# A change to a kernel

A Trainium2 kernel in Tile. Each change is traced through the code before it is run; then its result is given, and at the end why.

## The reference

~~~python
import numpy as np
import jax
import jax.numpy as jnp
def _softmax(x, axis=-1):
    return jax.nn.softmax(x, axis=axis)
def _gelu(x):
    return jax.nn.gelu(x, approximate=True)
def _silu(x):
    return jax.nn.silu(x)
def _sigmoid(x):
    return jax.nn.sigmoid(x)
def _layernorm(x, axis=-1, eps=1e-05):
    m = jnp.mean(x, axis=axis, keepdims=True)
    v = jnp.var(x, axis=axis, keepdims=True)
    return (x - m) / jnp.sqrt(v + eps)
def _scatter_add(tgt, idx, src, axis=0):
    return tgt.at[idx].add(src)
def _segment_sum(src, seg, n):
    return jax.ops.segment_sum(src, seg, n)
kernel_name = 'mk_gnn_ffn_d1_gnn_r8_6ed4af'
def setup_inputs(seed: int=0):
    np.random.seed(seed)
    _w = jnp.asarray
    def _rec_inputs():
        import jax
        import jax.numpy as jnp
        _gk = jax.random.key(seed)
        x = -0.0003713 + 1 * jax.random.normal(jax.random.fold_in(_gk, 1), (6250, 256), jnp.float32)
        _s = jax.random.randint(jax.random.fold_in(_gk, 2), (100000,), 0, 6250, jnp.int32)
        _d = jax.random.randint(jax.random.fold_in(_gk, 3), (100000,), 0, 6250, jnp.int32)
        _loop = jnp.arange(6250, dtype=jnp.int32)
        src = jnp.concatenate([_s, _d, _loop])
        dst = jnp.concatenate([_d, _s, _loop])
        _o = jnp.argsort(dst, stable=True)
        src = src[_o]
        dst = dst[_o]
        return (x, src, dst)
    x, src, dst = _rec_inputs()
    def _L0_gnn_setup():
        import jax, jax.numpy as jnp
        import numpy as np
        N = 6250
        E = 50000
        IN_DIM = 256
        H = 8
        D = 32
        LN_EPS = 1e-05
        key = jax.random.key(seed)
        k_x, k_e, k_w, k_a = jax.random.split(key, 4)
        x = jax.random.normal(k_x, (N, IN_DIM), dtype=jnp.float32)
        edge_index = jax.random.randint(k_e, (2, E), 0, N, dtype=jnp.int32)
        w_lim = np.sqrt(6.0 / (IN_DIM + H * D)) * np.sqrt(2.0)
        W = jax.random.uniform(k_w, (IN_DIM, H * D), minval=-w_lim, maxval=w_lim, dtype=jnp.float32)
        a_lim = np.sqrt(6.0 / (2 * D + 1))
        k_as, k_ad = jax.random.split(k_a)
        a_src = jnp.broadcast_to(jax.random.uniform(k_as, (1, D), minval=-a_lim, maxval=a_lim, dtype=jnp.float32), (H, D)).copy()
        a_dst = jnp.broadcast_to(jax.random.uniform(k_ad, (1, D), minval=-a_lim, maxval=a_lim, dtype=jnp.float32), (H, D)).copy()
        gamma = jnp.ones((H * D,), dtype=jnp.float32)
        beta = jnp.zeros((H * D,), dtype=jnp.float32)
        return {'x': x, 'edge_index': edge_index, 'W': W, 'a_src': a_src, 'a_dst': a_dst, 'gamma': gamma, 'beta': beta}
    _L0_gnn_all = _L0_gnn_setup()
    _L0_gnn_in = {k: v for k, v in _L0_gnn_all.items() if k in ('W', 'a_src', 'a_dst', 'gamma', 'beta')}
    del _L0_gnn_all
    def _L0_ffn_setup():
        import jax, jax.numpy as jnp
        import numpy as np
        B, S, H, F, E, K = (8, 512, 256, 512, 16, 2)
        EPS = 1e-05
        key = jax.random.key(seed)
        ks = jax.random.split(key, 9)
        sc = 0.02
        return {'x': jax.random.normal(ks[0], (B, S, H), dtype=jnp.float32), 'gate_w': jax.random.normal(ks[1], (H, E), dtype=jnp.float32) * sc, 'gate_b': jnp.zeros((E,), dtype=jnp.float32), 'w1': jax.random.normal(ks[2], (E, H, F), dtype=jnp.float32) * sc, 'b1': jnp.zeros((E, F), dtype=jnp.float32), 'w2': jax.random.normal(ks[3], (E, F, H), dtype=jnp.float32) * sc, 'b2': jnp.zeros((E, H), dtype=jnp.float32), 'gamma': jnp.ones((H,), dtype=jnp.float32), 'beta': jnp.zeros((H,), dtype=jnp.float32)}
    _L0_ffn_all = _L0_ffn_setup()
    _L0_ffn_in = {k: v for k, v in _L0_ffn_all.items() if k in ('gate_w', 'gate_b', 'w1', 'b1', 'w2', 'b2', 'gamma', 'beta')}
    del _L0_ffn_all
    return {'x': x, 'src': src, 'dst': dst, 'L0_gnn_W': _L0_gnn_in['W'], 'L0_gnn_a_src': _L0_gnn_in['a_src'], 'L0_gnn_a_dst': _L0_gnn_in['a_dst'], 'L0_gnn_gamma': _L0_gnn_in['gamma'], 'L0_gnn_beta': _L0_gnn_in['beta'], 'L0_ffn_gate_w': _L0_ffn_in['gate_w'], 'L0_ffn_gate_b': _L0_ffn_in['gate_b'], 'L0_ffn_w1': _L0_ffn_in['w1'], 'L0_ffn_b1': _L0_ffn_in['b1'], 'L0_ffn_w2': _L0_ffn_in['w2'], 'L0_ffn_b2': _L0_ffn_in['b2'], 'L0_ffn_gamma': _L0_ffn_in['gamma'], 'L0_ffn_beta': _L0_ffn_in['beta']}
def reference(x, src, dst, L0_gnn_W, L0_gnn_a_src, L0_gnn_a_dst, L0_gnn_gamma, L0_gnn_beta, L0_ffn_gate_w, L0_ffn_gate_b, L0_ffn_w1, L0_ffn_b1, L0_ffn_w2, L0_ffn_b2, L0_ffn_gamma, L0_ffn_beta):
    import jax
    import jax.numpy as jnp
    def _L0_gnn_ref(x, edge_index, W, a_src, a_dst, gamma, beta):
        import jax, jax.numpy as jnp
        import numpy as np
        N = 6250
        E = 50000
        IN_DIM = 256
        H = 8
        D = 32
        LN_EPS = 1e-05
        n = x.shape[0]
        src, dst = (edge_index[0], edge_index[1])
        hh = (x @ W).reshape(n, H, D)
        s_src = jnp.einsum('nhd,hd->nh', hh, a_src)
        s_dst = jnp.einsum('nhd,hd->nh', hh, a_dst)
        scores = jax.nn.leaky_relu(s_src[src] + s_dst[dst], negative_slope=0.2)
        m = jax.ops.segment_max(scores, dst, num_segments=n)
        e = jnp.exp(scores - m[dst])
        denom = jax.ops.segment_sum(e, dst, num_segments=n)
        alpha = e / denom[dst]
        msgs = hh[src] * alpha[:, :, None]
        out = jax.ops.segment_sum(msgs, dst, num_segments=n).reshape(n, H * D)
        out = out + x
        mu = jnp.mean(out, axis=-1, keepdims=True)
        var = jnp.mean(jnp.square(out - mu), axis=-1, keepdims=True)
        out = (out - mu) / jnp.sqrt(var + LN_EPS) * gamma + beta
        return jax.nn.elu(out)
    def _L0_ffn_ref(x, gate_w, gate_b, w1, b1, w2, b2, gamma, beta):
        import jax, jax.numpy as jnp
        import numpy as np
        B, S, H, F, E, K = (8, 512, 256, 512, 16, 2)
        EPS = 1e-05
        gate_logits = x @ gate_w + gate_b
        topk_vals, topk_idx = jax.lax.top_k(gate_logits, K)
        topk_w = jax.nn.softmax(topk_vals, axis=-1)
        h = jax.nn.relu(jnp.einsum('bsh,ehf->bsef', x, w1) + b1)
        expert_out = jnp.einsum('bsef,efh->bseh', h, w2) + b2
        sel = jnp.take_along_axis(expert_out, topk_idx[:, :, :, None], axis=2)
        moe = jnp.sum(topk_w[..., None] * sel, axis=2)
        y = x + moe
        mu = jnp.mean(y, axis=-1, keepdims=True)
        var = jnp.var(y, axis=-1, keepdims=True)
        return (y - mu) / jnp.sqrt(var + EPS) * gamma + beta
    edge_index = jnp.stack([src, dst])
    x = x + _L0_gnn_ref(_layernorm(x, axis=-1), edge_index, L0_gnn_W, L0_gnn_a_src, L0_gnn_a_dst, L0_gnn_gamma, L0_gnn_beta)
    x = x + _L0_ffn_ref(_layernorm(x, axis=-1)[None], L0_ffn_gate_w, L0_ffn_gate_b, L0_ffn_w1, L0_ffn_b1, L0_ffn_w2, L0_ffn_b2, L0_ffn_gamma, L0_ffn_beta)[0]
    return x
_drawn_inputs = setup_inputs
def setup_inputs(seed=0):
    import zlib
    import numpy as np
    out = dict(_drawn_inputs(seed))
    spreads = {'L0_gnn_gamma': (1.0, 0.2),
     'L0_gnn_beta': (0.0, 0.1),
     'L0_ffn_gate_b': (0.0, 0.318),
     'L0_ffn_b1': (0.0, 0.8),
     'L0_ffn_b2': (0.0, 0.296),
     'L0_ffn_gamma': (1.0, 0.2),
     'L0_ffn_beta': (0.0, 0.1)}
    factors = {}
    for name, (base, spread) in spreads.items():
        noise = np.random.default_rng([zlib.crc32(name.encode()), seed]).standard_normal(out[name].shape)
        drawn = base * np.exp(spread * noise) if base else spread * noise
        out[name] = jnp.asarray(drawn.astype(out[name].dtype))
    for name, factor in factors.items():
        out[name] = (out[name] * factor).astype(out[name].dtype)
    return out
~~~

## The kernel

This version passes the check below. Parts that the changes do not touch are left out, as marked.

~~~python
from collections import deque
from contextlib import ExitStack
import concourse.bass as bass
import concourse.tile as tile
from concourse import mybir
from concourse.bass import ds
from concourse.masks import make_identity
from concourse._compat import with_exitstack
F32 = mybir.dt.float32
BF16 = mybir.dt.bfloat16
U8 = mybir.dt.uint8
I32 = mybir.dt.int32
U32 = mybir.dt.uint32
AF = mybir.ActivationFunctionType
ALU = mybir.AluOpType
AX = mybir.AxisListType
ET = mybir.EngineType
P = 128
EPS = 1e-5
BIG = 1e30
LARGE = 40.0
CT = 31
GROUPS = (8, 8, 8, 7)
LAG = 3
SLACK = 24
ROUNDS = ((14,), (26,), (35,), (43,), (49,))
# ... lines 27 to 47 left out
):
    nc = tc.nc
    nc.scalar.preload_act_table_set("natural_log_exp_and_others")
    N, C = x.shape
    NE = src.shape[0]
    H, D = a_src.shape
    E, _, F = w1.shape
    KC = C // P
    FC = F // P
    NB = -(-N // P)
    LAST = N - (NB - 1) * P
    CE = CT * P
    NK = -(-NE // CE)
    NT = NK * CT
    PADN = N
    D1 = D + 1
    RA = H * D1
    R = RA + 2 * H
    S3 = 3 * 2 * H
    TR = -(-NT // P)
    DUMP = (NB + 1) * P
    ends = [r[-1] for r in ROUNDS]
    begins = [0] + ends[:-1]
    PAGES = [2 * (hi - lo) + E - 1 for lo, hi in zip(begins, ends)]
    parts = []
    for r, cuts in enumerate(ROUNDS):
        lo, done = begins[r], 0
        for hi in cuts:
            n = PAGES[r] if hi == cuts[-1] else max(0, 2 * (hi - begins[r]) - E + 1)
            parts.append((lo, hi, r, hi == cuts[-1], n - done))
            lo, done = hi, n
    assert max(PAGES) <= P
    assert LAST < P and N % P and NE > (NK - 1) * CE and ends[-1] == NB
    const = ctx.enter_context(tc.tile_pool(name="const", bufs=1))
    dram = ctx.enter_context(tc.tile_pool(name="dram", bufs=1, space=bass.MemoryType.DRAM))
    table = dram.tile([NB * P, R], F32, name="table")
    stab = dram.tile([NB * P, H], F32, name="stab")
    abd = dram.tile([(NB + 1) * P, S3], BF16, name="abd")
    dlb = dram.tile([TR * P, P], U8, name="dlb")
    b1d = dram.tile([E, P, FC], F32, name="b1d")
    accd = dram.tile([(NB + 2) * P, RA], F32, name="accd")
    xg = [dram.tile([n * P, C], F32, name=f"xg{r}") for r, n in enumerate(PAGES)]
    yg = [dram.tile([n * P, C], F32, name=f"yg{r}") for r, n in enumerate(PAGES)]
    ident = const.tile([P, P], F32, name="ident")
    make_identity(nc, ident)
    ones = const.tile([P, P], F32, name="ones")
    nc.vector.memset(ones, 1.0)
    irow = const.tile([P, P], F32, name="irow")
    nc.gpsimd.iota(irow, pattern=[[1, P]], base=0, channel_multiplier=0, allow_small_or_imprecise_dtypes=True)
    imp = const.tile([P, P], F32, name="imp")
    nc.gpsimd.iota(imp, pattern=[[1, P]], base=0, channel_multiplier=-1, allow_small_or_imprecise_dtypes=True)
    nodes = const.tile([P, NB], F32, name="nodes")
    nc.gpsimd.iota(nodes, pattern=[[P, NB]], base=0, channel_multiplier=1, allow_small_or_imprecise_dtypes=True)
    eps = const.tile([P, 1], F32, name="eps")
    nc.vector.memset(eps, EPS)
    src_sb = const.tile([P, NT + 1], I32, name="src_sb")
    dl = const.tile([P, NT], F32, name="dl")
    base_i = const.tile([1, NK], I32, name="base_i")
    base_w = const.tile([1, NK], I32, name="base_w")
    down = const.tile([P, NK], F32, name="down")
    flag = const.tile([1, 1], I32, name="flag")
# ... lines 109 to 123 left out
    hxp = ctx.enter_context(tc.tile_pool(name="hxp", bufs=4))
    prep = ctx.enter_context(ExitStack())
    ed = prep.enter_context(tc.tile_pool(name="ed", bufs=1))
    dst_i = ed.tile([P, NT], I32, name="dst_i")
# ... lines 128 to 130 left out
    xs = ed.tile([P, NB, C], F32, name="xs")
    nc.vector.memset(xs[:, NB - 1, :], 0.0)
    batches = []
    while not batches or batches[-1][1] < NB:
        i = batches[-1][1] if batches else 0
        batches.append((i, min(NB, i + (2, 6, 8)[min(2, len(batches))])))
    for i, j in batches:
        n = min(j, NB - 1) - i
        if n:
            nc.sync.dma_start(xs[:, i : i + n, :], x[i * P : (i + n) * P, :].rearrange("(i p) c -> p i c", p=P))
    nc.sync.dma_start(xs[:LAST, NB - 1, :], x[(NB - 1) * P : N, :])
    wx = ed.tile([P, KC, C + 2 * H], F32, name="wx")
    nc.scalar.dma_start(wx[:, :, :C], W.rearrange("(k p) c -> p k c", p=P))
    abr = []
    for j, a in enumerate((a_src, a_dst)):
        ab = ed.tile([P, C], F32, name=f"ab{j}")
        nc.scalar.dma_start(ab, a.rearrange("h d -> (h d)").partition_broadcast(P))
        abr.append(ab)
    nc.sync.dma_start(base_i[:, : NK - 1], dst[0 : (NK - 1) * CE].rearrange("(k e) -> e k", e=CE)[0:1, :])
    nc.sync.dma_start(base_i[:, NK - 1 :], dst[(NK - 1) * CE : (NK - 1) * CE + 1].rearrange("(k e) -> e k", e=1))
    edge_list(nc.sync, dst_i, dst)
    edge_list(nc.sync, src_sb, src)
    def row_of(ap, n, name):
        t = const.tile([P, n], F32, name=name)
        nc.sync.dma_start(t, ap.partition_broadcast(P))
        return t
    gg = row_of(g_gamma, C, "gg")
# ... lines 158 to 161 left out
    gw = const.tile([P, KC, E], F32, name="gw")
    nc.sync.dma_start(gw, gate_w.rearrange("(k p) e -> p k e", p=P))
    rest = const.tile([P, NB, C], F32, name="rest")
    mv2 = const.tile([P, NB, 2], F32, name="mv2")
    rstd = const.tile([P, NB], F32, name="rstd")
    def stats(pool, rows, mv):
        s6 = pool.tile([P, 6], F32, name="s6")
        nc.vector.bn_stats(s6, rows)
        nc.vector.bn_aggr(mv, s6)
    def inv_std(dest, var):
        nc.scalar.activation(dest, var, AF.Ln, bias=eps)
        nc.scalar.activation(dest, dest, AF.Exp, scale=-0.5)
    def gather(k, g0, n):
        hx = hxp.tile([P, n, R], F32, name="hx")
        for g in range(n):
            c = k * CT + g0 + g
            t = nc.gpsimd.indirect_dma_start(
                out=hx[:, g, :],
                out_offset=None,
                in_=table[:, :],
                in_offset=bass.IndirectOffsetOnAxis(ap=src_sb[:, c : c + 1], axis=0),
            )
        return hx, t
    sd = ed.tile([P, NB, 2 * H], F32, name="sd")
    ss, sdt = sd[:, :, :H], sd[:, :, H:]
    top = ed.tile([P, 2 * H], F32, name="top")
    with tc.tile_pool(name="a1", bufs=1) as a1, tc.tile_pool(name="a3", bufs=3) as a3, tc.tile_pool(
        name="aps", bufs=4, space=bass.MemoryType.PSUM
    ) as aps:
        for j, ab in enumerate(abr):
            for k in range(KC):
                pr = a3.tile([P, C], F32, name="wa")
# ... lines 194 to 197 left out
        pc = aps.tile([P, C + 2 * H], F32, name="ph")
# ... lines 199 to 202 left out
        low = a1.tile([P, NB], F32, name="low")
        valid = a1.tile([P, 1], F32, name="valid")
        nc.vector.tensor_scalar(valid, nodes[:, NB - 1 : NB], float(N), None, op0=ALU.is_lt)
        st = a1.tile([P, NB, 2], F32, name="st")
        hrs = []
        for i in range(6):
            hr = a1.tile([P, R], F32, name=f"hr{i}")
            nc.vector.memset(hr[:, :RA], 1.0)
            hrs.append(hr)
        def windows():
            base_f = a1.tile([1, NK], F32, name="base_f")
            nc.vector.tensor_copy(base_f, base_i)
            bb = aps.tile([P, NK], F32, name="pxt")
            nc.tensor.matmul(bb, lhsT=ones[:1, :], rhs=base_f, start=True, stop=True)
            base_b = a1.tile([P, NK], F32, name="base_b")
# ... lines 218 to 220 left out
            d3 = dl.rearrange("p (k g) -> p k g", g=CT)
            nc.vector.tensor_tensor(d3, d3, base_b[:, :, None].to_broadcast([P, NK, CT]), ALU.subtract)
            dlt = a1.tile([P, TR, P], U8, name="dlt")
            for i in range(TR):
                n = min(P, NT - i * P)
                pt = aps.tile([P, P], F32, name="pxt")
                nc.tensor.transpose(pt[:n, :], dl[:, i * P : i * P + n], ident)
                nc.scalar.copy(dlt[:n, i, :], pt[:n, :])
                nc.sync.dma_start(dlb[i * P : i * P + n, :], dlt[:n, i, :])
            b1r = a1.tile([E, F], F32, name="b1r")
            nc.scalar.dma_start(b1r, b1)
            b1t = a1.tile([P, E, FC], F32, name="b1t")
            for f in range(FC):
                pt = aps.tile([P, E], F32, name="pxt")
# ... lines 235 to 237 left out
            two = a1.tile([P, 2], F32, name="two")
            nc.vector.tensor_reduce(two[:, 0:1], dl, AX.X, ALU.max)
            nc.vector.tensor_reduce(two[:, 1:2], dl, AX.X, ALU.min)
            nc.vector.tensor_scalar(two[:, 1:2], two[:, 1:2], -1.0, float(P - 1), op0=ALU.mult, op1=ALU.add)
            pw = aps.tile([2, P], F32, name="pxt")
            nc.tensor.transpose(pw, two, ident)
            far = a1.tile([2, 1], F32, name="far")
            nc.vector.tensor_reduce(far, pw, AX.X, ALU.max)
            pf_ = a1.tile([1, 2], F32, name="pf_")
            pp = aps.tile([1, 2], F32, name="ph")
# ... lines 248 to 250 left out
        for q, (i0, i1) in enumerate(batches):
# ... lines 252 to 257 left out
            for b in range(i0, i1):
                pt = aps.tile([P, KC, P], F32, name="pxt")
                for k in range(KC):
                    nc.tensor.transpose(pt[:, k, :], xs[:, b, k * P : (k + 1) * P], ident)
                xt = a3.tile([P, KC, P], F32, name="xt")
                nc.scalar.copy(xt, pt)
                ph = aps.tile([P, C + 2 * H], F32, name="ph")
# ... lines 265 to 281 left out
        for n in GROUPS[:2]:
            early.append(gather(0, sum(GROUPS[: len(early)]), n))
        ext = a1.tile([P, 2 * H], F32, name="ext")
        nc.vector.tensor_reduce(ext[:, :H], ss.rearrange("p b h -> p h b"), AX.X, ALU.max)
        nc.vector.tensor_reduce(ext[:, H:], ss.rearrange("p b h -> p h b"), AX.X, ALU.min)
        nc.vector.tensor_scalar_mul(ext[:, H:], ext[:, H:], -1.0)
        pe = aps.tile([2 * H, P], F32, name="pxt")
        nc.tensor.transpose(pe, ext, ident)
        ex = a1.tile([2 * H, 1], F32, name="ex")
        nc.vector.tensor_reduce(ex, pe, AX.X, ALU.max)
        pb = aps.tile([P, 2 * H], F32, name="ph")
        nc.tensor.matmul(
# ... lines 294 to 296 left out
        tmp = a1.tile([P, NB, H], F32, name="tmp")
        m_ = a1.tile([P, NB, H], F32, name="m_")
        abt = a1.tile([P, NB, 2 * H], F32, name="abt")
# ... lines 300 to 304 left out
        ab3 = a1.tile([P, NB, 3, 2 * H], BF16, name="ab3")
# ... lines 306 to 312 left out
        nil = a1.tile([P, RA], F32, name="nil")
        nc.vector.memset(nil, 0.0)
        nib = a1.tile([P, S3], BF16, name="nib")
        nc.vector.memset(nib, 0.0)
        nc.sync.dma_start(abd[NB * P :, :], nib)
        nc.sync.dma_start(accd[(NB - 1) * P : NB * P, :], nil)
        bad = a1.tile([1, 3 * NK], F32, name="bad")
        nc.vector.memset(bad, -1.0)
        nc.vector.tensor_scalar_add(bad[:, 0:2], pf_, -float(P - 1))
        nc.vector.tensor_copy(bad[:, 2:3], base_f[:, 0:1])
        nc.vector.tensor_scalar(bad[:, 3:4], base_f[:, NK - 1 :], -1.0, float(N - P), op0=ALU.mult, op1=ALU.add)
        nc.vector.tensor_reduce(bad[:, 4:5], top[:1, :], AX.X, ALU.max)
        nc.vector.tensor_scalar_add(bad[:, 4:5], bad[:, 4:5], -LARGE)
        step = bad[:, NK : 2 * NK - 1]
# ... lines 327 to 332 left out
        need = a1.tile([1, NK], F32, name="need")
        nc.vector.memset(need, 0.0)
        for b in range(NB):
            k = min(NK - 1, int((P * (b + 1) + SLACK) * NE / (N * CE)))
            when.setdefault(k, []).append(b)
            if k < NK - 1:
                nc.vector.memset(need[:, k + 1 : k + 2], float(P * (b + 1)))
        late = a1.tile([1, NK], F32, name="late")
        nc.vector.tensor_sub(late, need, base_f)
        worst = a1.tile([1, 2], F32, name="worst")
        nc.vector.tensor_reduce(worst[:, 0:1], bad, AX.X, ALU.max)
        nc.vector.tensor_reduce(worst[:, 1:2], late, AX.X, ALU.max)
        nc.vector.tensor_max(worst[:, 0:1], worst[:, 0:1], worst[:, 1:2])
        nc.vector.tensor_scalar(worst[:, 0:1], worst[:, 0:1], 0.0, None, op0=ALU.is_gt)
        nc.vector.tensor_copy(flag, worst[:, 0:1])
        keep = a1.tile([1, NK], F32, name="keep")
# ... lines 349 to 351 left out
    def load(ap, lo_, hi_, engines=mybir.ALL_ENGINES, after=()):
        with ExitStack() as order:
            for i in after:
                order.enter_context(tc.issue_after(i.ins))
            return nc.values_load(ap, engines=engines, min_val=lo_, max_val=hi_)
    with tc.If(load(flag[:, 0:1], 0, 1) > 0):
        with tc.tile_pool(name="m1", bufs=1) as m1, tc.tile_pool(name="m2", bufs=2) as m2, tc.tile_pool(
            name="mps", bufs=1, space=bass.MemoryType.PSUM
        ) as mps:
            ext2 = m1.tile([P, 2, NK], F32, name="ext2")
            dst_f = m1.tile([P, NT + 1], F32, name="dst_f")
            nc.vector.memset(dst_f[:, NT:], float(N - 1))
            nc.vector.tensor_copy(dst_f[:, :NT], dst_i)
            low = m1.tile([P, 1], F32, name="low")
            nc.vector.tensor_scalar(low, nodes[:, NB - 1 : NB], float(N) - 0.5, -BIG, op0=ALU.is_gt, op1=ALU.mult)
            sl = m1.tile([P, H], F32, name="sl")
            nc.vector.tensor_scalar(sl, ss[:, NB - 1, :], low, None, op0=ALU.add)
            nc.sync.dma_start(stab[: (NB - 1) * P, :].rearrange("(b p) h -> p b h", p=P), ss[:, : NB - 1, :])
            nc.sync.dma_start(stab[(NB - 1) * P :, :], sl)
            d3 = dst_f[:, :NT].rearrange("p (k g) -> p k g", g=CT)
            nc.vector.tensor_reduce(ext2[:, 0, :], d3, AX.X, ALU.min)
            nc.vector.tensor_reduce(ext2[:, 1, :], d3, AX.X, ALU.max)
            lim = m1.tile([P, 2], F32, name="lim")
            nc.gpsimd.iota(lim[:, 0:1], pattern=[[0, 1]], base=0, channel_multiplier=P, allow_small_or_imprecise_dtypes=True)
            nc.vector.tensor_scalar_add(lim[:, 1:2], lim[:, 0:1], float(P - 1))
            cond = m1.tile([P, NK], F32, name="cond")
            both = []
            for j, op in enumerate((ALU.min, ALU.max)):
                pk = mps.tile([NK, P], F32, name="pk")
                nc.tensor.transpose(pk, ext2[:, j, :], ident)
                col = m1.tile([NK, 1], F32, name=f"col{j}")
                nc.vector.tensor_reduce(col, pk, AX.X, op)
                pr = mps.tile([P, NK], F32, name="pr")
                nc.tensor.transpose(pr, col.to_broadcast([NK, P]), ident[:NK, :NK])
                row = m1.tile([P, NK], F32, name=f"row{j}")
                nc.vector.tensor_copy(row, pr)
# ... lines 388 to 390 left out
            rng = m1.tile([P, 2], F32, name="rng")
            seq = m1.tile([P, NK], F32, name="seq")
            nc.gpsimd.iota(seq, pattern=[[CT, NK]], base=CT, channel_multiplier=0, allow_small_or_imprecise_dtypes=True)
            inv = m1.tile([P, NK], F32, name="inv")
            nc.vector.tensor_scalar(inv, seq, -1.0, float(NT + CT), op0=ALU.mult, op1=ALU.add)
            nc.vector.tensor_mul(seq, seq, cond)
            nc.vector.tensor_mul(inv, inv, cond)
            nc.vector.tensor_reduce(rng[:, 1:2], seq, AX.X, ALU.max)
            nc.vector.tensor_reduce(rng[:, 0:1], inv, AX.X, ALU.max)
            nc.vector.tensor_scalar(rng[:, 0:1], rng[:, 0:1], -1.0, float(NT), op0=ALU.mult, op1=ALU.add)
            nc.vector.tensor_tensor(rng[:, 0:1], rng[:, 0:1], rng[:, 1:2], ALU.min)
            lims = []
            for j in range(2):
                pr = mps.tile([1, P], F32, name="pk")
                nc.tensor.transpose(pr, rng[:, j : j + 1], ident)
                t = m1.tile([1, P], I32, name=f"lims{j}")
                nc.vector.tensor_copy(t, pr)
                lims.append(t)
            def tile_of(b, t):
                idx = m2.tile([P, 1], I32, name="midx")
                nc.vector.tensor_copy(idx, src_sb[:, ds(t, 1)])
                dc = m2.tile([P, 1], F32, name="mdc")
                nc.vector.tensor_scalar_add(dc, dst_f[:, ds(t, 1)], -float(P * b))
                got = []
                for j, ap in enumerate((table, stab)):
                    g = m2.tile([P, (R, H)[j]], F32, name=f"mg{j}")
# ... lines 417 to 425 left out
            for b in range(NB):
                t0 = load(lims[0][:, b : b + 1], 0, NT, after=done)
                t1 = load(lims[1][:, b : b + 1], 0, NT, after=done)
                cur = m1.tile([P, H], F32, name="cur")
                nc.vector.memset(cur, -BIG)
                with tc.For_i(t0, t1, 1) as t:
                    dc, hx, gs = tile_of(b, t)
                    pd = mps.tile([P, P], F32, name="pk")
                    nc.tensor.transpose(pd, dc.to_broadcast([P, P]), ident)
                    off = m2.tile([P, P], F32, name="off")
                    nc.vector.tensor_scalar(off, pd, nodes[:, 0:1], -BIG, op0=ALU.not_equal, op1=ALU.mult)
                    ps = mps.tile([P, H, P], F32, name="ps")
                    for h in range(H):
                        nc.tensor.transpose(ps[:, h, :], gs[:, h : h + 1].to_broadcast([P, P]), ident)
                    sc = m2.tile([P, H, P], F32, name="sc")
                    nc.vector.tensor_tensor(sc, ps, off[:, None, :].to_broadcast([P, H, P]), ALU.add)
                    red = m2.tile([P, H], F32, name="red")
                    nc.vector.tensor_reduce(red, sc, AX.X, ALU.max)
                    nc.vector.tensor_max(cur, cur, red)
                sh = m1.tile([P, H], F32, name="sh")
                nc.vector.tensor_add(sh, cur, sdt[:, b, :])
                nc.vector.scalar_tensor_tensor(sh, sh, 0.2, sh, op0=ALU.mult, op1=ALU.max)
                abg = m1.tile([P, 2 * H], F32, name="abg")
                nc.vector.tensor_sub(abg[:, :H], sdt[:, b, :], sh)
                nc.vector.scalar_tensor_tensor(abg[:, H:], sdt[:, b, :], 0.2, sh, op0=ALU.mult, op1=ALU.subtract)
                tot = m1.tile([P, RA], F32, name="tot")
                nc.vector.memset(tot, 0.0)
                with tc.For_i(t0, t1, 1) as t:
                    dc, hx, gs = tile_of(b, t)
                    oh = m2.tile([P, P], F32, name="moh")
                    nc.vector.tensor_scalar(oh, irow, dc, None, op0=ALU.is_equal)
                    pd = mps.tile([P, P], F32, name="pk")
                    nc.tensor.transpose(pd, oh, ident)
                    ohT = m2.tile([P, P], F32, name="mohT")
                    nc.vector.tensor_copy(ohT, pd)
                    pm = mps.tile([P, 2 * H], F32, name="pr")
                    nc.tensor.matmul(pm, lhsT=ohT, rhs=abg, start=True, stop=True)
                    uv = m2.tile([P, 2 * H], F32, name="muv")
# ... lines 464 to 469 left out
                    nc.vector.tensor_tensor(
                        rows, rows, uv[:, :H].unsqueeze(2).to_broadcast([P, H, D1]), ALU.mult
                    )
                    pa = mps.tile([P, RA], F32, name="pa")
                    nc.tensor.matmul(pa, lhsT=oh, rhs=hx[:, :RA], start=True, stop=True)
                    nc.vector.tensor_add(tot, tot, pa)
                done = (nc.sync.dma_start(accd[b * P : (b + 1) * P, :], tot),)
    prep.close()
    late = ctx.enter_context(tc.tile_pool(name="late", bufs=1))
    v8 = late.tile([P, NB, 8], F32, name="v8")
    i8 = late.tile([P, NB, 8], U32, name="i8")
    nc.vector.tensor_scalar_add(fb, fb, -1.0)
    pos = [late.tile([P, NB], I32, name=f"pos{k}") for k in range(2)]
    gate = [late.tile([P, NB], F32, name=f"gate{k}") for k in range(2)]
    owner = [late.tile([1, p[-1]], I32, name=f"owner{i}") for i, p in enumerate(parts)]
    page = [late.tile([1, p[-1]], I32, name=f"page{i}") for i, p in enumerate(parts)]
    gives = late.tile([P, NB, E + 2], F32, name="gives")
    b2r = late.tile([E + 2, C], F32, name="b2r")
    nc.vector.memset(b2r, 1.0)
    nc.sync.dma_start(b2r[:E, :], b2)
    nc.sync.dma_start(b2r[E : E + 1, :], f_beta.rearrange("(a c) -> a c", a=1))
    tri = late.tile([P, P], F32, name="tri")
    nc.vector.tensor_scalar(tri, irow, nodes[:, 0:1], None, op0=ALU.is_gt)
    count = late.tile([P, E], F32, name="count")
    edge = late.tile([P, E], F32, name="edge")
    here = late.tile([P, E], F32, name="here")
    opened = late.tile([P, 1], F32, name="opened")
    whose = late.tile([P, 1], F32, name="whose")
    full_at = late.tile([P, 1], F32, name="full_at")
    was_due = late.tile([P, 1], F32, name="was_due")
    ahead = late.tile([P, 1], F32, name="ahead")
    nc.vector.tensor_scalar(ahead, nodes[:, 0:1], float(P), float(P), op0=ALU.mult, op1=ALU.add)
    first_row = late.tile([P, 1], F32, name="first_row")
    nc.vector.tensor_scalar_mul(first_row, nodes[:, 0:1], float(P))
    with tc.tile_pool(name="w2", bufs=2) as w2_, tc.tile_pool(name="w3", bufs=3) as w3_, tc.tile_pool(
        name="rt", bufs=1
    ) as rt, tc.tile_pool(name="e2", bufs=2) as e2, tc.tile_pool(
        name="wk", bufs=1, space=bass.MemoryType.PSUM
    ) as wk, tc.tile_pool(name="wps", bufs=2, space=bass.MemoryType.PSUM) as wps:
        along = wk.tile([P, P + 1], F32, name="along")
        nc.vector.tensor_copy(along[:, :P], irow)
        nc.vector.tensor_copy(along[:, P:], nodes[:, 0:1])
        zero = w2_.tile([P, C], F32, name="zero", bufs=1)
        nc.vector.memset(zero, 0.0)
        ZR = 8
        def clear(r):
            for t in range(0, PAGES[r], ZR):
                n = min(ZR, PAGES[r] - t)
                nc.sync.dma_start(
                    xg[r][t * P : (t + n) * P, :].rearrange("(p j) c -> p j c", p=P),
                    zero[:, None, :].to_broadcast([P, n, C]),
                )
        def node_block(b):
            n = P if b < NB - 1 else LAST
            a = w2_.tile([P, RA], F32, name="a")
            nc.sync.dma_start(a, accd[b * P : (b + 1) * P, :])
            xb = w2_.tile([P, C], F32, name="xb")
            if n < P:
                nc.vector.memset(xb, 0.0)
            nc.sync.dma_start(xb[:n], x[b * P : b * P + n, :])
            den = w2_.tile([P, H], F32, name="den")
            ar = a.rearrange("p (h d) -> p h d", h=H)
            nc.vector.tensor_scalar_max(den, ar[:, :, D], 1e-30)
            nc.vector.reciprocal(den, den)
            z = w2_.tile([P, C], F32, name="z")
            nc.vector.tensor_tensor(
                z.rearrange("p (h d) -> p h d", h=H),
                ar[:, :, :D],
                den[:, :, None].to_broadcast([P, H, D]),
                ALU.mult,
            )
            nc.vector.scalar_tensor_tensor(z, xb, rstd[:, b : b + 1], z, op0=ALU.mult, op1=ALU.add)
            mv = w2_.tile([P, 2], F32, name="mv")
            stats(w2_, z, mv)
            inv_std(mv[:, 1:2], mv[:, 1:2])
            nc.vector.scalar_tensor_tensor(z, z, mv[:, 0:1], gg, op0=ALU.subtract, op1=ALU.mult)
            nc.vector.scalar_tensor_tensor(z, z, mv[:, 1:2], gb, op0=ALU.mult, op1=ALU.add)
            neg = w2_.tile([P, C], F32, name="neg")
            nc.scalar.activation(neg, z, AF.Exp)
            nc.vector.scalar_tensor_tensor(xb, z, 0.0, xb, op0=ALU.max, op1=ALU.add)
            nc.vector.scalar_tensor_tensor(xb, neg, 1.0, xb, op0=ALU.min, op1=ALU.add)
            mv = mv2[:, b, :]
            stats(w2_, xb, mv)
            inv_std(mv[:, 1:2], mv[:, 1:2])
            y = w2_.tile([P, C], F32, name="y")
            nc.vector.tensor_scalar(y, xb, mv[:, 0:1], mv[:, 1:2], op0=ALU.subtract, op1=ALU.mult)
            nc.vector.tensor_add(rest[:, b, :], xb, fb)
            pt = wk.tile([P, KC, P], F32, name="pt")
            for k in range(KC):
                nc.tensor.transpose(pt[:, k, :], y[:, k * P : (k + 1) * P], ident)
            yt = w2_.tile([P, KC, P], F32, name="yt")
            nc.scalar.copy(yt, pt)
            pl = wk.tile([P, E], F32, name="pt")
            for k in range(KC):
                nc.tensor.matmul(pl, lhsT=yt[:, k, :], rhs=gw[:, k, :], start=(k == 0), stop=(k == KC - 1))
            lg = w2_.tile([P, E], F32, name="lg")
            nc.vector.tensor_add(lg, pl, gtb)
            nc.vector.max(v8[:, b, :], lg)
            nc.vector.max_index(i8[:, b, :], v8[:, b, :], lg)
        def routing(i):
# ... lines 570 to 572 left out
            ex2 = rt.tile([P, nb], F32, name="ex2")
# ... lines 574 to 579 left out
            ids = rt.tile([P, nb, 2], F32, name="ids")
            nc.vector.tensor_copy(ids, i8[:, lo:hi, :2])
            sel = []
            for k in range(2):
                t = rt.tile([P, nb, E], F32, name=f"sel{k}")
                nc.vector.tensor_tensor(
                    t,
                    irow[:, None, :E].to_broadcast([P, nb, E]),
                    ids[:, :, k : k + 1].to_broadcast([P, nb, E]),
                    ALU.is_equal,
                )
                sel.append(t)
            cnt = rt.tile([P, nb, E], F32, name="cnt")
            nc.vector.tensor_add(cnt, sel[0], sel[1])
            if hi == NB:
                valid = rt.tile([P, 1], F32, name="valid")
# ... lines 596 to 598 left out
            half = rt.tile([P, nb, E], F32, name="tot0")
            for t, k, g in ((gs, 0, g0), (half, 1, g1)):
                nc.vector.tensor_tensor(t, sel[k], g.unsqueeze(2).to_broadcast([P, nb, E]), ALU.mult)
            nc.vector.tensor_add(gs, gs, half)
            nc.vector.tensor_scalar_mul(gives[:, lo:hi, E], mv2[:, lo:hi, 1], -1.0)
# ... lines 604 to 606 left out
            place = rt.tile([P, nb, E], F32, name="place")
            own = rt.tile([P, nb, E], F32, name="own")
            tot = [rt.tile([P, nb, E], F32, name=f"tot{k}") for k in range(2)]
            flat = cnt.rearrange("p b e -> p (b e)")
            for t, m in ((place, tri), (own, ones)):
                pk = wk.tile([P, nb * E], F32, name="pt")
# ... lines 613 to 627 left out
            else:
                nc.vector.tensor_tensor(place, place, count[:, None, :].to_broadcast([P, nb, E]), ALU.add)
            nc.vector.tensor_add(count, count, incl[:, nb - 1, :])
            over = rt.tile([P, E], F32, name="over")
            nc.vector.tensor_sub(over, count, edge)
            mult = rt.tile([P, nb], F32, name="mult")
            nc.vector.tensor_scalar_mul(mult, irow[:, :nb], float(P))
            gtm = rt.tile([P, E, nb], F32, name="gtm")
            nc.vector.tensor_tensor(
                gtm,
                over.unsqueeze(2).to_broadcast([P, E, nb]),
                mult[:, None, :].to_broadcast([P, E, nb]),
                ALU.is_gt,
            )
            ets = [rt.tile([P, E], F32, name=f"ets{k}") for k in range(2)]
            nt = rt.tile([P, E], F32, name="nt")
# ... lines 644 to 652 left out
            there = rt.tile([P, E], F32, name="there")
            nc.vector.tensor_sub(there, tiles_to, nt)
            nc.vector.scalar_tensor_tensor(there, there, float(P), edge, op0=ALU.mult, op1=ALU.subtract)
            if begin:
                nc.vector.tensor_tensor(place, place, there[:, None, :].to_broadcast([P, nb, E]), ALU.add)
            else:
                jump = rt.tile([P, E], F32, name="jump")
                nc.vector.tensor_sub(jump, there, here)
                beyond = rt.tile([P, nb, E], F32, name="tot0")
                nc.vector.tensor_tensor(beyond, place, edge[:, None, :].to_broadcast([P, nb, E]), ALU.is_ge)
                nc.vector.tensor_tensor(beyond, beyond, jump[:, None, :].to_broadcast([P, nb, E]), ALU.mult)
                nc.vector.tensor_tensor(place, place, here[:, None, :].to_broadcast([P, nb, E]), ALU.add)
                nc.vector.tensor_add(place, place, beyond)
            for k in range(2):
                nc.vector.tensor_mul(sel[k], sel[k], place)
                pf = rt.tile([P, nb], F32, name="pf")
                nc.vector.tensor_reduce(pf, sel[k], AX.X, ALU.add)
                nc.vector.tensor_copy(pos[k][:, lo:hi], pf)
            le = rt.tile([P, E], F32, name="le")
# ... lines 672 to 674 left out
            else:
                own1 = rt.tile([P, 1], F32, name="own1")
                nc.vector.tensor_reduce(own1, le, AX.X, ALU.add)
                old = rt.tile([P, 1], F32, name="old")
                nc.vector.tensor_scalar(old, nodes[:, 0:1], opened, None, op0=ALU.is_lt)
                nc.vector.scalar_tensor_tensor(whose, whose, old, own1, op0=ALU.mult, op1=ALU.add)
            if not (begin and flush):
                of = rt.tile([P, E], F32, name="of")
                nc.vector.tensor_scalar(of, irow[:, :E], whose, None, op0=ALU.is_equal)
                nc.vector.tensor_mul(le, of, there)
                back = rt.tile([P, 1], F32, name="back")
# ... lines 686 to 693 left out
                due_now = rt.tile([P, 1], F32, name="due_now")
# ... lines 695 to 702 left out
                pr = wk.tile([P, 1], F32, name="pt")
                nc.tensor.matmul(pr, lhsT=tri, rhs=due_now, start=True, stop=True)
                rank = rt.tile([P, 1], F32, name="rank")
                nc.vector.tensor_copy(rank, pr)
                take = rt.tile([P, mt], F32, name="take")
# ... lines 708 to 711 left out
                pp = wk.tile([1, mt], F32, name="pt")
# ... lines 713 to 724 left out
            po = wk.tile([1, mt], F32, name="pt")
# ... lines 726 to 730 left out
        def to_send(b):
            y = e2.tile([P, C], F32, name="ys", bufs=5)
            nc.vector.scalar_tensor_tensor(
                y, rest[:, b, :], mv2[:, b, 0:1], fb, op0=ALU.subtract, op1=ALU.subtract
            )
            nc.scalar.activation(y, y, AF.Copy, scale=mv2[:, b, 1:2])
            return y
# ... lines 738 to 757 left out
        def weights(i, j):
# ... lines 759 to 764 left out
            xr = e2.tile([P, C], F32, name="xr")
# ... lines 766 to 770 left out
            w1s = e2.tile([P, KC, F], F32, name="w1s")
            nc.sync.dma_start(w1s, w1[ds(e, 1)].rearrange("a (k p) f -> p (a k) f", p=P))
            b1s = e2.tile([P, FC], F32, name="b1s", bufs=3)
            nc.sync.dma_start(b1s, b1d[ds(e, 1)].rearrange("a p f -> (a p) f"))
            return i, j, e, w1s, b1s, xr
        def turned(i, j, e, w1s, b1s, xr):
            w2s = e2.tile([P, FC, C], F32, name="w2s")
            last = nc.sync.dma_start(w2s, w2[ds(e, 1)].rearrange("a (k p) c -> p (a k) c", p=P))
            taken.append((last,))
            pt = wk.tile([P, KC, P], F32, name="pt")
            for k in range(KC):
                nc.tensor.transpose(pt[:, k, :], xr[:, k * P : (k + 1) * P], ident)
            xt = e2.tile([P, KC, P], F32, name="xt")
            marks["act"] = nc.scalar.copy(xt, pt)
            return i, j, w1s, w2s, b1s, xt
        def hidden(i, j, w1s, w2s, b1s, xt):
            ph = wk.tile([P, FC, P], F32, name="ph")
# ... lines 788 to 796 left out
            hT = e2.tile([P, FC, P], F32, name="hT")
# ... lines 798 to 800 left out
        def rows_out(i, j, w2s, hT):
            po = wk.tile([P, C], F32, name="po")
            for f in range(FC):
                marks["pe"] = nc.tensor.matmul(po, lhsT=hT[:, f, :], rhs=w2s[:, f, :], start=(f == 0), stop=(f == FC - 1))
            yr = e2.tile([P, C], F32, name="yr")
            marks["act"] = nc.scalar.copy(yr, po)
            r = parts[i][2]
            row = j * P
            if parts[i][-1] < PAGES[r]:
                row = load(
                    page[i][:, j : j + 1], 0, (PAGES[r] - 1) * P, engines=(ET.Activation,), after=stored[-1:]
                )
            t = nc.scalar.dma_start(yg[r][ds(row, P), :], yr)
            for o in written[r]:
                tc.declare_no_dep(t.ins, o.ins, reason="each tile has rows of its own")
            written[r].append(t)
            stored.append(t)
        def fetched_rows(i, b, into):
            n = P if b < NB - 1 else LAST
            for k in range(2):
                t = nc.gpsimd.indirect_dma_start(
                    out=into[:n, k, :C],
                    out_offset=None,
                    in_=yg[parts[i][2]][:, :],
                    in_offset=bass.IndirectOffsetOnAxis(ap=pos[k][:n, b : b + 1], axis=0),
                )
            return into
        def result(i, b, got):
            n = P if b < NB - 1 else LAST
            pt = wps.tile([E + 2, P], F32, name="agg")
            nc.tensor.transpose(pt, gives[:, b, :], ident)
            gt = e2.tile([E + 2, P], F32, name="gt")
            nc.scalar.copy(gt, pt)
            pb = wps.tile([P, C], F32, name="pm")
            nc.tensor.matmul(pb, lhsT=gt, rhs=b2r, start=True, stop=True)
            y = e2.tile([P, C], F32, name="y2")
# ... lines 837 to 841 left out
            mv = e2.tile([P, 2], F32, name="omv")
            stats(e2, y, mv)
            inv_std(mv[:, 1:2], mv[:, 1:2])
            o = e2.tile([P, C], F32, name="o")
# ... lines 846 to 850 left out
        def result_out(b, n, o):
            nc.scalar.dma_start(out[b * P : b * P + n, :], o[:n])
        scat, due = deque(), deque()
        at = [None] * 3
        groups = [0]
        stored_by = {}
        def stages():
            if at[2]:
                rows_out(*at[2])
            at[2] = hidden(*at[1]) if at[1] else None
            at[1] = turned(*at[0]) if at[0] else None
            at[0] = None
            groups[0] += 1
            if due and groups[0] >= stored_by.get(due[0][0], groups[0] + 1):
                t = due.popleft()
                at[0] = weights(*t)
        def scatters(n):
            for _ in range(min(n, len(scat))):
                t = scat.popleft()
                scatter(*t)
                if not any(o[0] == t[0] for o in scat):
                    stored_by[t[0]] = groups[0] + LAG
        def some():
            scatters(4)
            stages()
        def part_due(i):
            lo, hi = parts[i][:2]
            routing(i)
            scat.extend((i, b, k) for b in range(lo, hi) for k in range(2))
            due.extend((i, j) for j in range(parts[i][-1]))
        used = []
        fetched = []
        def fetch(k):
            after = fetched[-2][2:] if k > 1 else ()
            r0 = load(base_i[:, k : k + 1], 0, N - 1, engines=(ET.SP,), after=after)
            abw = w3_.tile([P, S3], BF16, name="abw", bufs=4)
            nc.sync.dma_start(abw, abd[ds(r0, P), :])
            dlr = w3_.tile([P, CT, P], U8, name="dlr")
            t0 = k * CT
            came = nc.sync.dma_start(
                dlr.rearrange("p t e -> p (t e)"),
                dlb[t0 : t0 + CT, :].rearrange("t e -> (t e)").partition_broadcast(P),
            )
            fetched.append((abw, dlr, came))
        def blocks(bs):
            for b in bs:
                node_block(b)
                for i, p in enumerate(parts):
                    if b == p[1] - 1:
                        part_due(i)
        BOUNDS = [(sum(GROUPS[:i]), n) for i, n in enumerate(GROUPS)]
        sums = []
        def look(k, i):
            abw, dlr, _ = fetched[k]
            g0, n = BOUNDS[i]
            with ExitStack() as order:
                if len(weighed) > 0:
                    order.enter_context(tc.issue_after(weighed[-1].ins))
                ohT = w3_.tile([P, n, P], BF16, name="ohT")
                nc.vector.tensor_tensor(
                    ohT,
                    dlr[:, g0 : g0 + n, :],
                    along[:, None, P:].to_broadcast([P, n, P]),
                    ALU.is_equal,
                )
                oh = w3_.tile([P, n, P], F32, name="oh")
                nc.vector.tensor_tensor(
                    oh,
                    along[:, None, :P].to_broadcast([P, n, P]),
                    dl[:, k * CT + g0 : k * CT + g0 + n, None].to_broadcast([P, n, P]),
                    ALU.is_equal,
                )
            pm = wps.tile([P, n * (S3 + H)], F32, name="pm")
            with ExitStack() as order:
                if sums:
                    order.enter_context(tc.issue_after(sums[-1].ins))
                for g in range(n):
                    t = nc.tensor.matmul(
# ... lines 929 to 935 left out
        fetch(1)
        looks = deque([look(0, 0)])
        for k in range(NK):
            after = used[-2] if k > 1 else ()
            agg = wps.tile([P, RA], F32, name="agg")
            for g0, n in BOUNDS:
                oh, pm, looked = looks.popleft()
                if len(weighed) + 1 < NK * len(GROUPS):
                    looks.append(look(*divmod(len(weighed) + 1, len(GROUPS))))
                    looked = looks[-1][-1]
                hx, gathered = early.pop(0) if early else gather(k, g0, n)
                uv = w3_.tile([P, n, 2 * H], F32, name="uv")
                with ExitStack() as order:
                    if weighed:
                        order.enter_context(tc.issue_after(weighed[-1].ins))
                    nc.vector.tensor_reduce(
                        uv, pm[:, : n * S3].rearrange("p (n t h) -> p n h t", n=n, t=3), AX.X, ALU.add
                    )
                nc.vector.tensor_tensor(uv, uv, hx[:, :, RA:], ALU.mult)
                wt = pm[:, n * S3 :].rearrange("p (n h) -> p n h", n=n)
                nc.vector.tensor_tensor(wt, uv[:, :, :H], uv[:, :, H:], ALU.max)
                rows = hx[:, :, :RA].rearrange("p n (h d) -> p n h d", h=H)
                weighed.append(
                    nc.vector.tensor_tensor(rows, rows, wt.unsqueeze(3).to_broadcast([P, n, H, D1]), ALU.mult)
                )
                with tc.issue_after(looked.ins):
                    for g in range(n):
                        t = nc.tensor.matmul(
                            agg,
                            lhsT=oh[:, g, :],
                            rhs=hx[:, g, :RA],
                            start=(g0 == 0 and g == 0),
                            stop=(carry is None and g0 + g == CT - 1),
                        )
                sums.append(t)
                some()
                if g0 == 0:
                    blocks(summed)
                    summed = []
                elif g0 == GROUPS[0] and k + 2 < NK:
                    fetch(k + 2)
            if carry is not None:
                shift = w2_.tile([P, P], F32, name="shift")
                nc.vector.tensor_scalar(shift, imp, down[:, k - 1 : k], None, op0=ALU.is_equal)
                nc.tensor.matmul(agg, lhsT=shift, rhs=carry, start=False, stop=True)
            carry = w2_.tile([P, RA], F32, name="carry")
            nc.scalar.copy(carry, agg)
            r1 = load(base_w[:, k : k + 1], 0, DUMP, engines=(ET.Activation,), after=after)
            sent = nc.scalar.dma_start(accd[ds(r1, P), :], carry)
            used.append((sent,))
            summed.extend(when.get(k, ()))
            if k < len(ROUNDS):
                clear(k)
        sets = deque()
        for i, p in enumerate(parts):
            for b in range(p[0], p[1]):
                if not sets or len(sets[-1]) == 4 or parts[i][2] != parts[sets[-1][-1][0]][2]:
                    sets.append([])
                sets[-1].append((i, b))
        got = deque()
        def fetch_set(behind):
            hx = hxp.tile([P, 8, R], F32, name="hx")
            with tc.issue_after(behind.ins):
                for q, (i, b) in enumerate(sets.popleft()):
                    got.append((i, b, fetched_rows(i, b, hx[:, 2 * q : 2 * q + 2, :]), q == 0))
        def open_tiles(i):
            return any(t and parts[t[0]][2] == parts[i][2] for t in [*due, *at])
        for _ in range(3):
            fetch_set(gathered)
        blocks(summed)
        scatters(len(scat))
        outs = deque()
        held = 3
        while sets or got or due or any(at) or outs:
            stages()
            left = len(due) + sum(map(bool, at))
            pins = [m.ins for m in marks.values()]
            while outs and (len(outs) > 2 or not got):
                with tc.issue_after(marks["act"].ins):
                    result_out(*outs.popleft())
            for _ in range(2 if left else 4):
                if not got:
                    break
                with ExitStack() as order:
                    for m in pins:
                        order.enter_context(tc.issue_after(m))
                    i, b, rows, first = got.popleft()
                    outs.append(result(i, b, rows))
                if not got or got[0][3]:
                    held -= 1
            while sets and held < 4 and not any(open_tiles(i) for i, _ in sets[0]):
                fetch_set(scattered[-1][-1][1])
                held += 1
_INS = [
# ... lines 1030 to 1034 left out
_OUTS = [((6250, 256), "float32")]
def kernel(**inputs):
# ... lines 1037 to 1043 left out
    for name in _INS:
        a = _np.ascontiguousarray(inputs[name])
        arrays[f"in_{name}_dram"] = a
        args.append(nc.dram_tensor(f"in_{name}_dram", a.shape, _mybir.dt.from_np(a.dtype), kind="ExternalInput").ap())
    for i, (shape, dtype) in enumerate(_OUTS):
        dt = _mybir.dt.from_np(_np.dtype(dtype))
        args.append(nc.dram_tensor(f"out_{i}_dram", shape, dt, kind="ExternalOutput").ap())
    with _tile.TileContext(nc) as tc:
        kernel_body(tc, *args)
    r = _run(nc, [arrays], core_ids=[0])
    got = tuple(r.results[0][f"out_{i}_dram"] for i in range(len(_OUTS)))
    return got[0]
~~~

## The check

Each version is built for the chip and then run in the instruction-level simulator with its race detector on. The run must end, and the outputs must be finite and agree with the reference within bounds. A version can fail by a data race, a semaphore race, a deadlock, NaN or inf, wrong values, a read of memory that it has not written, or a refusal by the build. The simulator fills memory that was never written with NaN and refuses most reads of bytes that still belong to an earlier tile. Tile gives a tile its slot at its first write; tiles of one tag take their slots in the order in which the code first writes them, while other ready work may be reordered; a deadlock over slots is found when the kernel is built.

## Change 1, to the kernel above

~~~diff
--- before.py
+++ after.py
@@ -985,7 +985,7 @@
             used.append((sent,))
             summed.extend(when.get(k, ()))
             if k < len(ROUNDS):
-                clear(k)
+                pass
         sets = deque()
         for i, p in enumerate(parts):
             for b in range(p[0], p[1]):
~~~

### Trace

1. The diff has one hunk. In the loop `for k in range(NK)`, under `if k < len(ROUNDS):`, the call `clear(k)` becomes `pass`. `clear(r)` issued DMAs on the SP queue from `zero` into `xg[r]`, a DRAM tile of `PAGES[r] * P` rows by 256 floats. Nothing else changes: no tag, bank, shape or semaphore line is edited. `zero` keeps its memset and loses its readers.

2. Sizes first. `ROUNDS` gives ends 14, 26, 35, 43, 49 and begins 0, 14, 26, 35, 43. With E = 16, `PAGES[r] = 2*(hi-lo)+15`: 43, 39, 33, 31, 27. NE = 206250, CE = 3968, NK = 52, so all five clears ran at k = 0 to 4. They wrote every row: for r = 0, t = 0, 8, 16, 24, 32, 40 with n = 8 five times and then 3, which sums to 43 pages.

3. Who else writes `xg[r]`? The remaining writer is `scatter`, whose body lies in the omitted lines; it is called with `(i, b, k)` for each block b of a part and k in 0, 1. It sends a row per token per choice to position `pos[k][:, b]`. For r = 0 that is 14 blocks * 128 tokens * 2 = 3584 rows, which is 28 pages exactly. The tile has 43 pages, 5504 rows. Hence at least 1920 rows of `xg[0]` get no scattered row.

4. Does a middle and the last round fill? Round 2: 9 blocks, 2304 rows, against 33 * 128 = 4224. Round 4: 6 blocks, 5 full and one with LAST = 6250 - 48*128 = 106 tokens, so at most 1536 rows against 3456. Fifteen pages of slack remain in each round, since experts are padded to whole pages: `gtm` compares `over` with `mult` = multiples of 128 and counts tiles per expert.

5. Are the unfilled rows read? `due.extend((i, j) for j in range(parts[i][-1]))` queues every page of the part, 43 for round 0, each of which goes through `weights`, `turned`, `hidden`, `rows_out`. In `weights` the tile `xr = e2.tile([P, C], ...)` is allocated; its load is omitted, yet `turned` transposes `xr[:, k*P:(k+1)*P]` over all 128 partitions. The only store of dispatched tokens is `xg`, so `xr` comes from `xg[r]`, a page of 128 rows. Whether the omitted load could be an indirect one that skips rows is not printed; even then nothing printed in `turned` would spare unwritten partitions.

6. Could occupied pages be complete, with empty pages skipped? There are no `tc.If` blocks around pages in `stages()`: each popped `due` entry runs. Expert counts would also have to be exact multiples of 128 for no partial page to exist. With normal logits over 16 experts, 3584 rows give about 224 per expert, which is not a multiple. Partial pages are thus present in every round. Page 42 of round 0 would be occupied only when the experts need 43 pages.

7. What would an unwritten row hold? The simulator fills never-written memory with NaN. The DRAM tiles come from a bufs=1 pool with distinct names, so no earlier tile's bytes lie beneath. The question is whether the DMA read of `xg[r]` is reported as a read of unwritten memory, or the NaN is carried on. The stated check has a rule refusing bytes belonging to an earlier tile; for never-written bytes it fills NaN. If it is carried on, the NaN then goes into `xr`, into `nc.tensor.transpose(pt[:, k, :], xr[...], ident)`.

8. Is the damage contained? The transpose is a matmul against identity: out = in.T @ identity. A NaN row p of `xr` contracts over p: NaN * 0 = NaN would spread across the columns if the arithmetic is applied literally; if moved as data it stays in one column of `xt`. Either way NaN would be in `xt`, then `ph`, then perhaps relu, then `yr` and `yg`, if no read of it is refused. In `rows_out` the rows of `yg` for empty slots are never picked by `pos`, so contained NaN might not reach `out`; it still turns up on the way, which the check's finiteness clause catches at the DMA or the first engine instruction.

9. Ordering: removing the clears drops the clear-to-scatter write dependency, and the scatters have distinct positions. `zero` merely has no reader, and the SP queue has fewer instructions. No race or deadlock arises from that.

10. Weighing: the certain fault is the read of unwritten `xg` rows by page loads. It shows as NaN from the fill, on every schedule, at the first page with padding. A report in the form of an uninitialised read is the rival label for the same event; wrong finite values are less likely. The forecast is NaN on the way.

Verdict before the run: it produces NaN or inf (chance of passing: 4 in 100).

### Result

The version produced NaN or inf.

~~~text
NonfiniteError: xg0_67 has 4608 nan elements, 14.0625%
~~~

## Why change 1 failed

Another version passed the same check. Against the failing version:

~~~diff
--- before.py
+++ after.py
@@ -86,7 +86,8 @@
     dlb = dram.tile([TR * P, P], U8, name="dlb")
     b1d = dram.tile([E, P, FC], F32, name="b1d")
     accd = dram.tile([(NB + 2) * P, RA], F32, name="accd")
-    xg = [dram.tile([n * P, C], F32, name=f"xg{r}") for r, n in enumerate(PAGES)]
+    sent_to = [dram.tile([max(PAGES[q::2]) * P, C], F32, name=f"xg{q}") for q in range(2)]
+    xg = [sent_to[r % 2] for r in range(len(ROUNDS))]
     yg = [dram.tile([n * P, C], F32, name=f"yg{r}") for r, n in enumerate(PAGES)]
     ident = const.tile([P, P], F32, name="ident")
     make_identity(nc, ident)
@@ -512,13 +513,14 @@
         zero = w2_.tile([P, C], F32, name="zero", bufs=1)
         nc.vector.memset(zero, 0.0)
         ZR = 8
-        def clear(r):
-            for t in range(0, PAGES[r], ZR):
-                n = min(ZR, PAGES[r] - t)
-                nc.sync.dma_start(
-                    xg[r][t * P : (t + n) * P, :].rearrange("(p j) c -> p j c", p=P),
-                    zero[:, None, :].to_broadcast([P, n, C]),
-                )
+        uncleared = deque((q, t) for q in range(2) for t in range(0, max(PAGES[q::2]), ZR))
+        def clear():
+            q, t = uncleared.popleft()
+            n = min(ZR, max(PAGES[q::2]) - t)
+            nc.sync.dma_start(
+                sent_to[q][t * P : (t + n) * P, :].rearrange("(p j) c -> p j c", p=P),
+                zero[:, None, :].to_broadcast([P, n, C]),
+            )
         def node_block(b):
             n = P if b < NB - 1 else LAST
             a = w2_.tile([P, RA], F32, name="a")
@@ -984,8 +986,9 @@
             sent = nc.scalar.dma_start(accd[ds(r1, P), :], carry)
             used.append((sent,))
             summed.extend(when.get(k, ()))
-            if k < len(ROUNDS):
-                pass
+            if k > 1 and uncleared:
+                with tc.issue_after(fetched[-1][2].ins):
+                    clear()
         sets = deque()
         for i, p in enumerate(parts):
             for b in range(p[0], p[1]):
~~~

With `clear(k)` replaced by `pass`, no printed line writes the slots of `xg[r]` that no token takes. Each round has `2 * (hi - lo) + E - 1` pages. Round 0 has 43 pages, or 5504 rows, for 14 * 128 * 2 = 3584 token rows, because each expert's rows are padded to whole pages.

`weights` (load left out) likely fetches a full 128-row page into `xr`, which `turned` transposes whole. The message fits that: 4608 is 14.0625% of 32768 = 128 * 256, one page, and 4608 / 256 = 18 unwritten rows. The name `xg0_67` points to the round 0 tile. The check states that never-written memory holds NaN and that the outputs must be finite; the message shows that NaN in the DRAM tile `xg0` is reported too.

The repair restores the zeros. `uncleared` covers both `sent_to` buffers, 43 and 39 pages, in 6 + 5 = 11 DMAs, and `if k > 1 and uncleared:` issues them from k = 2 to k = 12. Later rounds reuse the buffers, so their spare slots may hold zeros or old finite rows, which `pos` should never pick. This cures the undefined read.

On a chip the old DRAM bytes are unknown. Finite ones would stay in unpicked rows. Whether a NaN pattern spreads through the transpose against `ident` is left open here, so harm is unclear. Not run.

The trace in hindsight. The forecast was right, by the real cause. Steps 3 and 5 decided it together: 3584 token rows in 5504, and every page sent through `turned`. Recounted: pages 43, 39, 33, 31, 27; NK 52; 1920 spare rows; LAST 106. Steps 3 and 5 rest on the left-out bodies of `scatter` and `weights`; step 6's "thus present in every round" leans on likely expert counts, and the message confirms one partly filled page, with 18 missing rows. The result settles step 7's question: the NaN fill is reported, not an unwritten read. It leaves step 8's doubt about spreading through the transpose open. The trace named no second fault.

To carry over. When a change removes the clearing of a padded DRAM buffer, count the rows the scatters write against the rows the page loads read; any slack row read is undefined data, even if its result is never picked.
